# A change to a kernel

A Trainium2 kernel in raw Bass. Each change is traced through the code before it is run; then its result is given, and at the end why.

## The inputs

The reference program's inputs, by name, type and shape:

~~~text
L0_attn_hidden_states: float32 [4, 256, 512]
L0_attn_Wq: float32 [4096, 512]
L0_attn_Wk: float32 [1024, 512]
L0_attn_Wv: float32 [1024, 512]
L0_attn_Wo: float32 [512, 4096]
L0_attn_Wg: float32 [4096, 512]
L0_attn_Win: float32 [32, 512]
L0_attn_dt_bias: float32 [32]
L0_attn_A_log_bias: float32 [32]
L0_attn_gnorm_w: float32 [128]
L0_ffn_w_gate: float32 [1376, 512]
L0_ffn_w_up: float32 [1376, 512]
L0_ffn_w_down: float32 [512, 1376]
L0_c: float32 [4, 512]
L0_wmod: float32 [512, 3072]
~~~

## The kernel

This version passes the check below. Parts that the changes do not touch are left out, as marked.

~~~python
import math
from contextlib import ExitStack
import concourse.bass as bass
from concourse import mybir
ALU = mybir.AluOpType
ACT = mybir.ActivationFunctionType
F32 = mybir.dt.float32
F32R = mybir.dt.float32r
P = 128
B, L, HID = 4, 256, 512
H, KVH, D = 32, 8, 128
CHUNK = 128
# ... lines 13 to 19 left out
HALF = B * L // 2
assert CHUNK == P and D == P and CPB == 2 and HALF == 512 and GRP == 4 and NT == 8
C_ID, C_COST, C_SINT, C_COS, C_SIN, C_TRI, C_SEL, C_END = 0, 128, 384, 640, 896, 1152, 1280, 1288
LANE = 32
# ... lines 24 to 35 stand in the diff
D_FIRST = 3
SERIES, INNER = (13, 11, 9, 7, 5, 3), 3
CHAIN_ABS = 3
# ... lines 39 to 43 left out
SA, CA, GA, SB, CB, GB = range(6)
MODS = (SA, CA, GA, GB, SB, CB)
def split_hi(engine, hi, full):
    return engine.tensor_copy(hi, full)
def split_lo(engine, lo, full, hi):
    return engine.tensor_tensor(lo, full, hi.bitcast(F32), ALU.subtract)
# ... lines 50 to 53 left out
def build(nc, x_in, cT_in, wmod_in, wq_in, wg_in, wkv_in, wo_in, win_in, rows_in, gnorm_in,
# ... lines 55 to 57 left out
    with ExitStack() as outer:
        place = {}
        def sb(name, shape, dt=F32, side=None):
            tensor = outer.enter_context(nc.sbuf_tensor(name, shape, dt, side=side))
            place[name] = nc.sbuf_top if side else nc.sbuf_base - 4 * math.prod(shape[1:])
# ... lines 63 to 77 left out
class Norm:
# ... lines 79 to 151 left out
    def vector_split(self, dve, t, with_lo=True):
# ... lines 153 to 155 left out
        if with_lo:
            dve.wait_ge(self.hi_done, t + 1)
            split_lo(self.nc.vector, lo, self.hf[:, t % self.hf_slots], hi).then_inc(self.lo_done, 1)
    def pool_split_lo(self, pool, t):
        hi, lo = self.hT_hi[:, :, t * P:(t + 1) * P], self.hT_lo[:, :, t * P:(t + 1) * P]
        pool.wait_ge(self.hi_done, t + 1)
        split_lo(self.nc.gpsimd, lo, self.hf[:, t % self.hf_slots], hi).then_inc(self.lo_done, 1)
def layer(nc, ctx, place, cst, x1, hT_hi, hT_lo, tok, modT, gnorm, ident, modrow, gT_dram,
          x_in, cT_in, wmod_in, wq_in, wg_in, wkv_in, wo_in, win_in, rows_in,
          gnorm_in, cst_in, wgu_in, wd_in, out, norm_rows, raw_pair):
    with ExitStack() as inner:
# ... lines 167 to 170 left out
        def over(name, shape, dt, address):
            return nc.alloc_sbuf_tensor_at(name, shape, dt, offset=address)
# ... lines 173 to 193 left out
        sq_parts = sb("sq_parts", [P, HALF], F32R)
        sq_top, sq_sum = sb("sq_top", [P // 2, HALF]), sb("sq_sum", [P // 2, HALF])
        prob_hi, prob_lo = (sb(n, [P, GRP, CHUNK], F32R) for n in ("prob_hi", "prob_lo"))
        rms = sb("rms", [P, HALF])
        z_hi, z_lo = sb("z_hi", [P, GRP, CHUNK], F32R), sb("z_lo", [P, GRP, CHUNK], F32R)
        sig = sb("sig", [P, HALF])
        q_cos, q_sin = sb("q_cos", [P, HALF]), sb("q_sin", [P, HALF])
        k_cos, k_sin = (q_cos[:, i * CPB * D:(i + 1) * CPB * D].rearrange("p (c d) -> p c d", c=CPB)
                        for i in range(2))
        ones = sb("ones_r", [P, P], F32R)
        eps_col = sb("eps_col", [P, 1])
        future = sb("future", [P, CHUNK])
        pairs = [ctx.enter_context(nc.psum_tensor(n, [P, 2, HALF], F32)) for n in ("ps_q_gt", "ps_kv_x")]
        ps_q, ps_g, ps_kv, ps_x = (pair[:, i] for pair in pairs for i in range(2))
        ps_s, ps_y, ps_ss, ps_o = (ps(n) for n in ("ps_s", "ps_y", "ps_ss", "ps_o"))
# ... lines 209 to 211 left out
        win, win_hi = (w[:].rearrange("p (k h) -> p k h", k=KT) for w in (q_cos, sq_parts))
# ... lines 213 to 217 left out
            raw_o[:, i // 2, i % 2 * NT * H:(i % 2 + 1) * NT * H].rearrange("p (t h) -> p t h", h=H)
            for i in range(6))
        zT = gT = [prob[0:H].rearrange("p h i -> p (h i)"), rms[0:H]]
# ... lines 221 to 227 stand in the diff
                          for i in range(2))
        ps_zT = ps_gT = [ps_x, ps_ss[:]]
        norm = Norm(ctx, nc, "1", norm_rows, x1, hT_hi, hT_lo, modT[:, 0], modT[:, 1], ident,
                    [ps_s, ps_y, ps_x, ps_ss], True, hf)
        grow = raw_o
# ... lines 233 to 239 stand in the diff
        hf2 = over("hf2", [P, 2, KT, L], F32, place["wg_hi"])
        xn2 = over("xn2", [P, 4, HID], F32, place["wg_lo"])
        prod = [raw[:].rearrange("p k d -> p (k d)") for raw in (raw_q, raw_g)]
        cells_of = {n: [place[n] + i * TILE for i in range(count)] for n, count in
                    (("sig", 1), ("q_cos", 1), ("q_sin", 1), ("wkv_lo", 2), ("wkv_hi", 2),
                     ("wo_lo", 4), ("wo_hi", 4), ("dec", 20))}
        qT_at, sg_at = ([place[n] + i * TILE for i in range(2 * GRP)] for n in ("qT", "sg"))
# ... lines 247 to 249 left out
        assert place["dec"] + 20 * TILE <= place["sig"] and place["q_sin"] == place["sig"] + 2 * TILE
        a_hi, a_lo = {}, {}
        for e, (i, it, half) in enumerate(FFN):
            a_hi[it, half] = over(f"a_hi{it}_{half}", [P, HALF], F32R, homes[2 * e])
            a_lo[it, half] = over(f"a_lo{it}_{half}", [P, HALF], F32R, homes[2 * e + 1])
        spare = homes[2 * len(FFN):]
        raw_d = [over(f"raw_d{i}", [P, HID], F32, at) for i, at in
                 enumerate(spare + [place["cst"] + 4 * C_COST + i * TILE for i in range(2)])]
        raw_d += [raw_w[i % 2][:, j:j + 2].rearrange("p k n -> p (k n)")
                  for i in (len(W_ORDER) - 2, len(W_ORDER) - 1) for j in (0, 2)]
        D_AT_ONCE = len(raw_d) - 4
        d_hi = [over(f"d_hi{i}", [P, HID], F32R, place["wg_hi"] + i * TILE) for i in range(D_FIRST)]
        d_lo = [over(f"d_lo{i}", [P, HID], F32R, place["wg_lo"] + i * TILE) for i in range(D_FIRST)]
# ... lines 263 to 266 left out
        res = [over(f"res{i}", [P, HID], F32, place[n] + D_FIRST * TILE)
# ... lines 268 to 289 left out
        s_ready = sem("s_ready")
        y_ready = sem("y_ready")
        x_ready = sem("x_ready")
        ss_ready = sem("ss_ready")
        o_ready = sem("o_ready")
# ... lines 295 to 297 left out
        rope_done = sem("rope_done")
# ... lines 299 to 306 left out
        kT_done = sem("kT_done")
# ... lines 308 to 314 left out
        plo_done = sem("plo_done")
        prob_done = sem("prob_done")
        sq_done = sem("sq_done")
        sqsum_done = sem("sqsum_done")
        sqhi_done = sem("sqhi_done")
        sqlo_done = sem("sqlo_done")
# ... lines 321 to 362 left out
        residual = [sem(f"residual_{n}") for n in ("pool", "dve")]
# ... lines 364 to 375 left out
        wlo_done = [sem(f"wlo_done_{n}") for n in ("pool", "dve")]
# ... lines 377 to 407 left out
        def scale_sum(engine, who, t):
            engine.tensor_tensor(x1[:, t], x1[:, t], grow[:, t // CPB], ALU.mult)\
                .then_inc(scaled[who], 1)
        def add_x(engine, queue, who, t, n):
            queue.wait_ge(scaled[who], n + 1)
            queue.wait_ge(xa_loaded[0 if t < 2 else 1 if t < 6 else 2], 16 * (2 if t < 2 else 1))
            engine.tensor_tensor(x1[:, t], x1[:, t], x_again[t], ALU.add).then_inc(residual[who], 1)
# ... lines 415 to 417 left out
        def _(sp):
# ... lines 419 to 456 left out
            for i in range(2):
                sp.wait_ge(gT_copied, i + 1)
                sp.dma_start(gT_dram[:, i * HALF:(i + 1) * HALF], gT[i]).then_inc(gT_stored, 16)
# ... lines 460 to 469 left out
            def step(g, t, project, next_batch, next_group):
                if t % 2 == 0 and next_batch:
                    sp.wait_ge(prob_done, g * 8 + (t + 1))
# ... lines 473 to 482 left out
            def load_w(i):
                sp.dma_start(raw_w[i % 2][:], wgu_in[W_ORDER[i]]).then_inc(w_loaded[i % 2], 16)
# ... lines 485 to 499 left out
                    sp.dma_start(qT[:, 0], x_in[2:6].rearrange("t p n -> p t n")).then_inc(xa_loaded[1], 16)
            groups(sp, step, between)
            step(KVH - 1, 4, False, True, False)
# ... lines 503 to 509 stand in the diff
            sp.wait_ge(residual[1], NT - POOL_TILES)
            sp.dma_start(grow[:].rearrange("p b n -> p (b n)"),
# ... lines 512 to 522 stand in the diff
            for t in range(NT):
                sp.wait_ge(res_done, t + 1)
                sp.dma_start(out[t], res[t % 2][:]).then_inc(out_stored[t % 2], 16)
# ... lines 526 to 528 left out
        def _(pe):
            def q_block(g, t, first=False):
# ... lines 531 to 535 left out
                for k in range(KT):
                    cut = slice(half * HALF, (half + 1) * HALF)
                    last = three_products(nc.tensor, ps_q, wq_hi[:, j, k], wq_lo[:, j, k],
                                          hT_hi[:, k, cut], hT_lo[:, k, cut], k == 0, k == KT - 1)
                last.then_inc(q_ready, 1)
            def g_block(g, t, k_from, k_to, first=False):
# ... lines 542 to 544 left out
                for k in range(k_from, k_to):
                    cut = slice(half * HALF, (half + 1) * HALF)
                    last = three_products(nc.tensor, ps_g, wg_hi[:, j, k], wg_lo[:, j, k],
# ... lines 548 to 550 left out
            def kv_chunk(g, b, c):
                bn = (b + 1) % B
                cut = slice((bn * CPB + c) * P, (bn * CPB + c + 1) * P)
                for k in range(KT):
                    last = three_products(nc.tensor, ps_kv[:, c * 2 * D:(c + 1) * 2 * D],
                                          hT_hi[:, k, cut], hT_lo[:, k, cut],
                                          wkv_hi[:, k], wkv_lo[:, k], k == 0, k == KT - 1)
                if c == CPB - 1:
                    last.then_inc(kv_ready, 1)
            def kv_batch(g, b):
                gw = g + 1 if b == B - 1 else g
                pe.wait_ge(kv_split, gw + 1)
                if b >= 0:
                    pe.wait_ge(kT_done, g * 4 + (b + 1))
# ... lines 565 to 572 left out
            def out_product(g, t):
# ... lines 574 to 582 left out
                last.then_inc(o_ready, 1)
            def mod_rows(m):
                pe.wait_ge(mod_loaded[m], 16)
                for k in range(KT):
                    nc.tensor.matmul(ps_rows[m][k * LANE:(k + 1) * LANE], silu_c[:, k], wmod[m][:, k],
                                     start=True, stop=True).then_inc(rows_ready, 1)
            def mod_turn(slot):
                pe.wait_ge(rows_copied, slot + 1)
                part = mod_part[slot % 2]
                for k in range(KT):
                    last = nc.tensor.matmul(ps_modT[:, slot, k], part[:, k * P:(k + 1) * P], sel[:, 0:B],
                                            start=True, stop=True)
                last.then_inc(mod_turned, 1)
# ... lines 596 to 609 left out
            def cumulative():
# ... lines 611 to 619 left out
                nc.tensor.matmul(ps_glast, ones[:].bitcast(F32), gdec, start=True, stop=True)\
# ... lines 621 to 624 left out
            mod_rows(SA)
            mod_rows(CA)
            mod_turn(0)
            mod_turn(1)
# ... lines 629 to 642 left out
            softplus_argument()
            pe.wait_ge(norm.hf_done, NT)
# ... lines 645 to 662 stand in the diff
            pe.wait_ge(late_modT_done, 2)
            def scores(g, t):
                b, c, half = t // 2, t % 2, t // 4
                pe.wait_ge(kT_done, g * 4 + (b + 1))
                pe.wait_ge(rope_done, g * 8 + (4 * half + 4))
                nc.tensor.matmul(ps_s[:].rearrange("p (h i) -> p h i", h=GRP),
                                 kT[:, b % 2, c * P:(c + 1) * P], qT[:, half, :, rows_of(t)],
                                 start=True, stop=True).then_inc(s_ready, 1)
            def y_product(g, t):
                b, c = t // 2, t % 2
                if c == 1:
                    pe.wait_ge(cross_done, g * 4 + (b + 1))
                    nc.tensor.matmul(ps_y[:], v[:, b % 2], cross[:].rearrange("p h i -> p (h i)"),
# ... lines 676 to 679 left out
                nc.tensor.matmul(ps_y[:], v_hi[:, b % 2, c], p_hi, start=c == 0, stop=False)
                nc.tensor.matmul(ps_y[:], v_lo[:, b % 2, c], p_hi, start=False, stop=False)
                pe.wait_ge(plo_done, g * 8 + (t + 1))
                nc.tensor.matmul(ps_y[:], v_hi[:, b % 2, c], p_lo, start=False, stop=True)\
# ... lines 684 to 689 left out
            def square_sum(g, t):
                pe.wait_ge(sqhi_done, g * 8 + (t + 1))
                pe.wait_ge(sqlo_done, g * 8 + (t + 1))
                nc.tensor.matmul(ps_ss[:], ones[:], sq_parts[:], start=True, stop=True)\
                    .then_inc(ss_ready, 1)
            def step(g, t, project, next_batch, next_group):
                b, c = t // 2, t % 2
                scores(g, t)
# ... lines 698 to 702 left out
                out_product(g, t)
# ... lines 704 to 708 left out
                    g_block(g, t, 2, KT)
                if c == 0 and next_batch:
# ... lines 711 to 721 stand in the diff
                if s == 1:
                    pe.wait_ge(hf2_done, 1)
                bank = (pairs[0], pairs[0], pairs[1], ps_s[:].unsqueeze(1), ps_y[:].unsqueeze(1))[s]
                for c in range(count):
                    for k in range(KT):
                        last = nc.tensor.transpose(bank[:, c, k * P:(k + 1) * P],
                                                   xn2[:, (first + c) % 4, k * P:(k + 1) * P], ident)
# ... lines 729 to 735 stand in the diff
                    pe.wait_ge(lo2_done[0], POOL_SETS)
                    pe.wait_ge(hf2_done, 2)
# ... lines 738 to 741 left out
                ffn_product(ps_g, i % 2, half, 0).then_inc(gate_ready, 1)
            def ffn_up(e):
                i, it, half = FFN[e]
                if e > 0:
                    pe.wait_ge(prod_done, e)
                ffn_product(ps_q, i % 2, half, 1).then_inc(up_ready, 1)
            def ffn_product(bank, s, half, u):
                cut, cols = slice(half * HALF, (half + 1) * HALF), slice(u * P, (u + 1) * P)
# ... lines 750 to 761 left out
            scores(g, 4)
            cross_scores(g, 4)
# ... lines 764 to 804 stand in the diff
            pe.wait_ge(alo_done, len(FFN))
            for k in range(IT):
# ... lines 807 to 814 left out
        def _(act):
            def swap(g, t, first=False):
# ... lines 817 to 819 left out
                nc.scalar.activation(q_sin[0:64], ps_q[64:128, :], ACT.Copy)
                nc.scalar.activation(q_sin[64:128], ps_q[0:64, :], ACT.Copy).then_inc(swap_done, 1)
            def exp_gate(g, t):
                act.wait_ge(g_ready, g * 8 + (t + 5))
                nc.scalar.activation(sig[:], ps_g, ACT.Exp, scale=-1.0).then_inc(esig_done, 1)
# ... lines 825 to 835 left out
            def decays(g, t):
# ... lines 837 to 845 left out
            def copy_v(g, b):
                act.wait_ge(kv_ready, g * 4 + (b + 2))
                ps_v = ps_kv.rearrange("p (c d) -> p c d", c=CPB)[:, :, D:2 * D]
                nc.scalar.activation(v[:, (b + 1) % 2], ps_v[:, 0], ACT.Copy)
                nc.scalar.activation(v_hi[:, (b + 1) % 2], ps_v, ACT.Copy).then_inc(v_done, 1)
            def round_squares(g, t):
                act.wait_ge(sqsum_done, g * 8 + (t + 1))
                nc.scalar.activation(sq_parts[0:64], sq_sum[:], ACT.Copy).then_inc(sqhi_done, 1)
            def copy_kT(g, b):
                act.wait_ge(kt_ready, g * 4 + (b + 2))
                nc.scalar.activation(kT[:, (b + 1) % 2], ps_kv[:, 0:CPB * P], ACT.Copy)\
                    .then_inc(kT_done, 1)
            def copy_rows(n):
                act.wait_ge(rows_ready, KT * (n + 1))
                if n >= 2:
                    act.wait_ge(mod_turned, n - 1)
                nc.scalar.activation(mod_part[n % 2], ps_rows[MODS[n]], ACT.Copy).then_inc(rows_copied, 1)
# ... lines 863 to 871 left out
            copy_rows(0)
            norm.scalar_rstd(act, 0)
            copy_rows(1)
# ... lines 875 to 877 left out
            nc.scalar.activation(modT[:, 0], ps_modT[:, 0], ACT.Copy).then_inc(modT_done, 1)
# ... lines 879 to 882 left out
                    norm.scalar_rstd(act, 1)
                norm.scalar_modulate(act, t)
# ... lines 885 to 903 stand in the diff
                        nc.scalar.activation(gT[i], ps_gT[i][0:H], ACT.Copy).then_inc(gT_copied, 1)
                        if i == 0:
                            act.wait_ge(cum_ready, 1)
                            nc.scalar.activation(tok[:, :, 0], ps_z, ACT.Copy, scale=-1.0)\
                                .then_inc(exp_done, 1)
                if t == -1:
                    decays(0, 0)
                sigmoid(0, t)
                if t == -4:
                    copy_kT(0, -1)
                    for i in range(2):
                        act.wait_ge(zT_ready, i + 1)
                        nc.scalar.activation(zT[i], ps_zT[i][0:H], ACT.Copy).then_inc(zT_copied, 1)
# ... lines 917 to 923 left out
            def squares(g, t):
                act.wait_ge(y_ready, g * 8 + (t + 1))
                nc.scalar.activation(sq_sum[:], ps_y[0:64], ACT.Square)
                nc.scalar.activation(sq_top[:], ps_y[64:128], ACT.Square).then_inc(sq_done, 1)
            def inverse_rms(g, t):
                act.wait_ge(ss_ready, g * 8 + (t + 1))
                nc.scalar.activation(rms[:], ps_ss[:], ACT.Ln, bias=eps_col[:], scale=1.0 / D)\
                    .then_inc(lnss_done, 1)
                act.wait_ge(lnss_done, g * 8 + (t + 1))
                nc.scalar.activation(rms[:], rms[:], ACT.Exp, scale=-0.5).then_inc(rms_done, 1)
            def split_head_hi(g, j):
                act.wait_ge(wh_loaded, g * 128 + 32 * (j + 1))
                nc.scalar.activation(wq_hi[:, j], raw_q[:], ACT.Copy)
                nc.scalar.activation(wg_hi[:, j], raw_g[:], ACT.Copy).then_inc(wh_hi_done, 1)
            def split_kv_hi(g):
                act.wait_ge(kv_loaded, g * 16 + 16)
                nc.scalar.activation(wkv_hi[:], raw_kv[:], ACT.Copy).then_inc(kv_hi_done, 1)
            def split_o_hi(g):
                act.wait_ge(o_ready, g * 8 + 1)
                act.wait_ge(wo_loaded, g * 16 + 16)
                nc.scalar.activation(wo_hi[:, 0:2], raw_o[:, 0:2], ACT.Copy).then_inc(wo_hi_done, 1)
            def split_late_o_hi(g):
                nc.scalar.activation(wo_hi[:, 2:4], raw_o[:, 2:4], ACT.Copy).then_inc(wo_late_hi, 1)
            def split_prob_hi(g, t):
                act.wait_ge(prob_done, g * 8 + (t + 1))
                nc.scalar.activation(prob_hi[:], prob[:], ACT.Copy).then_inc(phi_done, 1)
            def split_z_hi(g, t):
                act.wait_ge(z_done, g * 8 + (t + 1))
                nc.scalar.activation(z_hi[:], z[:], ACT.Copy).then_inc(zhi_done, 1)
            def step(g, t, project, next_batch, next_group):
# ... lines 954 to 961 left out
                if c == 1:
                    copy_kT(g, b)
                decays(g, t + 1)
# ... lines 965 to 969 left out
                if c == 0:
                    sigmoid(g, t)
                    copy_v(g, b)
                    inverse_rms(g, t)
                    split_prob_hi(g, t + 1)
                    split_z_hi(g, t)
                    exp_g(g, b)
                else:
                    inverse_rms(g, t)
                    split_prob_hi(g, t + 1)
                    split_z_hi(g, t)
# ... lines 981 to 991 stand in the diff
                    act.wait_ge(up_ready, LAST_OF[i - 2] + 1)
                nc.scalar.activation(w_hi[:, i % 2], raw_w[i % 2][:], ACT.Copy).then_inc(whi_done, 1)
            def ln_rstd(s):
                first, count = LN_SETS[s]
                span = slice(first, first + count)
                act.wait_ge(var2_done, s + 1)
                nc.scalar.activation(var[:, span], var[:, span], ACT.Ln).then_inc(lnvar2_done, 1)
                act.wait_ge(lnvar2_done, s + 1)
                nc.scalar.activation(rstd[:, span], var[:, span], ACT.Exp, scale=-0.5).then_inc(rstd2_done, 1)
            def ln_modulate(s):
                first, count = LN_SETS[s]
# ... lines 1003 to 1006 left out
                bank = (pairs[0], pairs[0], pairs[1], ps_s[:].unsqueeze(1), ps_y[:].unsqueeze(1))[s]
                for k in range(KT):
                    last = nc.scalar.activation(
                        hf2[:, s % 2, k, 0:count * P].rearrange("p (c i) -> p c i", c=count),
                        bank[:, 0:count, k * P:(k + 1) * P], ACT.Identity,
                        bias=modT[:, 2, k, b:b + 1], scale=modT[:, 3, k, b:b + 1])
                last.then_inc(hf2_done, 1)
            def ffn_exp(e):
                act.wait_ge(gate_ready, e + 1)
                if e >= 2:
                    act.wait_ge(alo_done, e - 1)
                nc.scalar.activation(prod[e % 2], ps_g, ACT.Exp, scale=-1.0).then_inc(fexp_done, 1)
# ... lines 1019 to 1023 left out
            def ffn_silu(e):
                act.wait_ge(gate_ready, e + 1)
                act.wait_ge(alo_done, e - 1)
                nc.scalar.activation(prod[e % 2], ps_g, ACT.Silu).then_inc(gate_used, 1)
            def ffn_hi(e):
                i, it, half = FFN[e]
                act.wait_ge(prod_done, e + 1)
                nc.scalar.activation(a_hi[it, half][:], prod[e % 2], ACT.Copy).then_inc(ahi_done, 1)
            def split_d_hi(k):
                act.wait_ge(d_loaded[0 if k < D_AT_ONCE else 1 + (k - D_AT_ONCE) // 2],
                            16 * D_AT_ONCE if k < D_AT_ONCE else 32)
                nc.scalar.activation(d_hi[k], raw_d[k][:] if k < D_AT_ONCE else raw_d[k], ACT.Copy)\
# ... lines 1036 to 1095 stand in the diff
                        split_d_hi(k)
            act.wait_ge(up_ready, len(FFN))
            for k in range(D_FIRST, IT):
                split_d_hi(k)
        @block.vector
        def _(dve):
# ... lines 1102 to 1105 left out
            def split_head_lo_g(g, j):
                dve.wait_ge(wh_hi_done, g * 4 + (j + 1))
                split_lo(nc.vector, wg_lo[:, j], raw_g[:], wg_hi[:, j])
            def split_head_lo_q(g, j):
                split_lo(nc.vector, wq_lo[:, j], raw_q[:], wq_hi[:, j]).then_inc(wh_split, 1)
# ... lines 1111 to 1117 left out
            def split_kv_lo(g):
                dve.wait_ge(kv_hi_done, g + 1)
                split_lo(nc.vector, wkv_lo[:], raw_kv[:], wkv_hi[:]).then_inc(kv_split, 1)
            def split_o_lo(g):
                dve.wait_ge(wo_hi_done, g + 1)
                split_lo(nc.vector, wo_lo[:, 0:2], raw_o[:, 0:2], wo_hi[:, 0:2]).then_inc(wo_split, 1)
            def copy_scalars(g, b, first=False):
                t0 = (b + 1) % B * CPB
                if first:
                    dve.wait_ge(chain, CHAIN_END)
                nc.vector.tensor_copy(scal[:, t0:t0 + CPB],
                                      tok[:, t0:t0 + CPB, :, group_slice(g, b, GRP)])\
                    .then_inc(scal_done, 1)
            def split_v_lo(g, b):
# ... lines 1132 to 1134 left out
                split_lo(nc.vector, v_lo[:, bn % 2], ps_v, v_hi[:, bn % 2]).then_inc(vlo_done, 1)
# ... lines 1136 to 1169 left out
            def add_out(g, t):
                dve.wait_ge(o_ready, g * 8 + (t + 1))
                nc.vector.tensor_tensor(x1[:, (t - 1) % NT], x1[:, (t - 1) % NT], ps_o[:], ALU.add)\
                    .then_inc(sums_done, 1)
# ... lines 1174 to 1265 left out
            for t in range(4, NT):
                norm.vector_split(dve, t, False)
                if t == 4:
# ... lines 1269 to 1271 left out
                    split_lo(nc.vector, win_lo[:], win, win_hi).then_inc(win_split, 1)
# ... lines 1273 to 1314 left out
            def probabilities(g, t):
                tile = t % NT
                dve.wait_ge(s_ready, g * 8 + (t + 1))
                dve.wait_ge(dec_done, g * 8 + (t + 1))
                for h in range(GRP):
                    last = nc.vector.scalar_tensor_tensor(
                        prob[:, h], ps_s[:, h * P:(h + 1) * P], scal[:, tile, 1, h:h + 1],
                        dec[:, tile // 2 % 2, h, tile % 2], ALU.mult, ALU.mult)
                last.then_inc(prob_done, 1)
# ... lines 1324 to 1332 left out
            def sum_squares(g, t):
                dve.wait_ge(sq_done, g * 8 + (t + 1))
                nc.vector.tensor_tensor(sq_sum[:], sq_sum[:], sq_top[:], ALU.add).then_inc(sqsum_done, 1)
            def gated_y(g, t):
# ... lines 1337 to 1341 left out
                dve.wait_ge(sqhi_done, g * 8 + (t + 1))
                split_lo(nc.vector, sq_parts[64:128], sq_sum[:], sq_parts[0:64]).then_inc(sqlo_done, 1)
            def split_prob_lo(g, t, tail=False):
                if tail:
                    dve.wait_ge(prob_done, g * 8 + (t + 1))
                    split_hi(nc.vector, prob_hi[:], prob[:]).then_inc(phi_done, 1)
                dve.wait_ge(phi_done, g * 8 + (t + 1))
                split_lo(nc.vector, prob_lo[:], prob[:], prob_hi[:]).then_inc(plo_done, 1)
            def normed_z(g, t):
                dve.wait_ge(zz_done, g * 8 + (t + 1))
                dve.wait_ge(rms_done, g * 8 + (t + 1))
                nc.vector.tensor_tensor(z[:], z[:], rms[:].rearrange("p (h i) -> p h i", h=GRP),
                                        ALU.mult).then_inc(z_done, 1)
            def split_z_lo(g, t):
                dve.wait_ge(zhi_done, g * 8 + (t + 2))
                split_lo(nc.vector, z_lo[:], z[:], z_hi[:]).then_inc(zlo_done, 1)
            def step(g, t, project, next_batch, next_group):
# ... lines 1359 to 1370 left out
                add_out(g, t)
# ... lines 1372 to 1376 left out
                if c == 0:
                    copy_scalars(g, b)
# ... lines 1379 to 1382 left out
                probabilities(g, t + 1)
                if c == 1:
                    cap(g, t)
# ... lines 1386 to 1395 stand in the diff
                dve.wait_ge(sg_done, g * 8 + 8)
                nc.vector.tensor_tensor(z[:], ps_y[:].rearrange("p (h i) -> p h i", h=GRP),
                                        sg[:, 1, :, rows_of(t)], ALU.mult).then_inc(zz_done, 1)
            def ln_stats(t):
                if t < POOL_TILES:
                    dve.wait_ge(residual[0], t + 1)
                else:
                    dve.wait_ge(residual[1], t - POOL_TILES + 1)
                nc.vector.bn_stats(stats[:, t], x1[:, t]).then_inc(stats2_done, 1)
                dve.wait_ge(stats2_done, t + 1)
                nc.vector.bn_aggr(mv[:, t], stats[:, t]).then_inc(mv2_done, 1)
            def ln_variance(s):
                first, count = LN_SETS[s]
                span = slice(first, first + count)
                dve.wait_ge(mv2_done, first + count)
                nc.vector.tensor_scalar(var[:, span], mv[:, span, 1], EPS, None, ALU.add).then_inc(var2_done, 1)
            def ln_normalise(s):
                first, count = LN_SETS[s]
                dve.wait_ge(rstd2_done, s + 1)
                if s >= 2:
                    dve.wait_ge(turned2, s - 1)
                for t in range(first, first + count):
                    nc.vector.tensor_scalar(xn2[:, t % 4], x1[:, t], mv[:, t, 0:1], rstd[:, t:t + 1],
                                            ALU.subtract, ALU.mult).then_inc(xn2_done, 1)
            def ln_cut(s):
                first, count = LN_SETS[s]
                return slice(first * P, (first + count) * P), hf2[:, s % 2, :, 0:count * P]
            def ln_hi(s):
                at, full = ln_cut(s)
                dve.wait_ge(hf2_done, s + 1)
                if s >= 2:
                    dve.wait_ge(kv_ready, KVH * B)
                split_hi(nc.vector, hT_hi[:, :, at], full).then_inc(hi2_done, 1)
            def ln_lo(s):
                at, full = ln_cut(s)
                dve.wait_ge(hi2_done, s + 1)
                split_lo(nc.vector, hT_lo[:, :, at], full, hT_hi[:, :, at]).then_inc(lo2_done[1], 1)
            def split_w_lo(i):
                dve.wait_ge(whi_done, i + 1)
                split_lo(nc.vector, w_lo[:, i % 2], raw_w[i % 2][:], w_hi[:, i % 2]).then_inc(wlo_done[1], 1)
            def ffn_cap(e):
                dve.wait_ge(fexp_done, e + 1)
                nc.vector.tensor_scalar(prod[e % 2], prod[e % 2], EXP_CAP, None, ALU.min)\
                    .then_inc(fcap_done, 1)
            def ffn_gated(e):
                dve.wait_ge(fsig_done, e + 1)
                nc.vector.tensor_tensor(prod[e % 2], ps_g, prod[e % 2], ALU.mult).then_inc(gate_used, 1)
            def ffn_prod(e):
                dve.wait_ge(gate_used, e + 1)
                dve.wait_ge(up_ready, e + 1)
                nc.vector.tensor_tensor(prod[e % 2], ps_q, prod[e % 2], ALU.mult).then_inc(prod_done, 1)
            def ffn_lo(e):
                i, it, half = FFN[e]
                dve.wait_ge(ahi_done, e + 1)
                split_lo(nc.vector, a_lo[it, half][:], prod[e % 2], a_hi[it, half][:]).then_inc(alo_done, 1)
            def split_d_lo(k):
                dve.wait_ge(dhi_done, k + 1)
                split_lo(nc.vector, d_lo[k], raw_d[k][:] if k < D_AT_ONCE else raw_d[k], d_hi[k])\
                    .then_inc(dlo_done, 1)
            probabilities(0, 0)
# ... lines 1456 to 1543 stand in the diff
                    for k in range(D_FIRST):
                        split_d_lo(k)
            for k in range(D_FIRST, IT):
# ... lines 1547 to 1557 left out
        def _(pool):
# ... lines 1559 to 1564 left out
            def split_late_o(g):
                pool.wait_ge(wo_late_hi, g + 1)
                split_lo(nc.gpsimd, wo_lo[:, 2:4], raw_o[:, 2:4], wo_hi[:, 2:4]).then_inc(wo_late, 1)
# ... lines 1568 to 1574 left out
            nc.gpsimd.memset(ones[:].bitcast(F32), 1.0).then_inc(ones_done, 1)
# ... lines 1576 to 1600 left out
            def residual_tile(t):
                pool.wait_ge(sums_done, KVH * NT - (NT - 1) + t + 1)
                pool.wait_ge(ga_loaded, 16)
                scale_sum(nc.gpsimd, 0, t)
                add_x(nc.gpsimd, pool, 0, t, t)
            def split_w_lo(i):
                pool.wait_ge(whi_done, i + 1)
                split_lo(nc.gpsimd, w_lo[:, i % 2], raw_w[i % 2][:], w_hi[:, i % 2]).then_inc(wlo_done[0], 1)
            def ln_lo(s):
                first, count = LN_SETS[s]
                at, full = slice(first * P, (first + count) * P), hf2[:, s % 2, :, 0:count * P]
                pool.wait_ge(hi2_done, s + 1)
                split_lo(nc.gpsimd, hT_lo[:, :, at], full, hT_hi[:, :, at]).then_inc(lo2_done[0], 1)
            def between(t):
                if t in (2, 3):
                    residual_tile(t - 2)
            groups(pool, step, between)
            residual_tile(2)
# ... lines 1619 to 1628 stand in the diff
def constants():
    import numpy as np
# ... lines 1631 to 1633 left out
    cst[:, C_TRI:C_TRI + P] = np.triu(np.ones((P, P)))
# ... lines 1635 to 1681 left out
~~~

## The check

Each version is built for the chip and then run in the instruction-level simulator with its race detector on. The run must end, and the outputs must be finite and agree with the reference within bounds. A version can fail by a data race, a semaphore race, a deadlock, NaN or inf, wrong values, a read of memory that it has not written, or a refusal by the build. The simulator fills memory that was never written with NaN and refuses most reads of bytes that still belong to an earlier tile.

## Change 1, to the kernel above

~~~diff
--- before.py
+++ after.py
@@ -24,12 +24,13 @@
 EXP_CAP = 1e18
 MASKED = -1e30
 POOL_TILES = 7
-FIRST_W = 3
+FIRST_W = 2
 W_ORDER = list(range(IT)) + list(range(FIRST_W))
 FFN = [(i, it, half) for i, it in enumerate(W_ORDER)
        for half in ((0,) if i < FIRST_W else (1,) if i >= IT else (0, 1))]
 LAST_OF = {i: max(e for e, f in enumerate(FFN) if f[0] == i) for i in range(len(W_ORDER))}
-EARLY_E = FIRST_W + 1
+EARLY_E = 3
+POOL_W = 3
 TILE = 4 * HID
 LN_SETS = ((0, 2), (2, 2), (4, 2), (6, 1), (7, 1))
 POOL_SETS = 2
@@ -221,7 +222,7 @@
         tri = cross[:, 0]
         hf = dec[:, 1].rearrange("p (s h) c i -> p s (h c) i", s=2)
         wmod = {SA: qT[:, 1], CA: sg[:, 1], SB: x1[:, 0:4], CB: x1[:, 4:8], GA: qT[:, 1], GB: sg[:, 1]}
-        ps_rows = {SA: ps_q, CA: ps_g, SB: ps_y[:], CB: ps_y[:], GA: ps_y[:], GB: ps_y[:]}
+        ps_rows = {SA: ps_q, CA: ps_g, SB: ps_y[:], CB: ps_kv, GA: ps_y[:], GB: ps_kv}
         mod_part = [part[:].rearrange("p h i -> p (h i)") for part in (z, expg)]
         ps_modT = ps_s[:, 0:6 * KT * B].rearrange("p (m k b) -> p m k b", m=6, k=KT)
         ps_z, ps_glast = (ps_o[:, i * NT * H:(i + 1) * NT * H].rearrange("p (t h) -> p t h", h=H)
@@ -233,7 +234,6 @@
         x_again = [raw[:].rearrange("p k d -> p (k d)") for raw in (raw_q, raw_g)] \
             + [qT[:, 0, i] for i in range(GRP)] + [sg[:, 0, i] for i in range(2)]
         sq_whole = over("sq_whole", [P, HALF], F32, place["sq_sum"])
-        sq_low = over("sq_low", [P, HALF], F32R, place["sq_top"])
         w_hi, w_lo = (over(n, [P, 2, KT, 2 * P], F32R, place[at])
                       for n, at in (("wgu_hi", "wq_hi"), ("wgu_lo", "wq_lo")))
         raw_w = [raw_pair, over("raw_gu", [P, KT, 2 * P], F32, place["sg"] + 2 * TILE)]
@@ -503,7 +503,7 @@
             sp.wait_ge(zz_done, (KVH - 1) * 8 + 4)
             load_w(1)
             sp.dma_start(sg[:, 0, 0:2], x_in[6:8].rearrange("t p n -> p t n")).then_inc(xa_loaded[2], 16)
-            for i in range(2, FIRST_W + 2):
+            for i in range(2, POOL_W + 2):
                 sp.wait_ge(wlo_done[0], i - 1)
                 load_w(i)
             sp.wait_ge(residual[0], POOL_TILES)
@@ -512,11 +512,11 @@
                          modrow[1].partition_broadcast(P)).then_inc(gb_loaded, 16)
             for k in range(D_AT_ONCE):
                 sp.dma_start(raw_d[k][:], wd_in[k]).then_inc(d_loaded[0], 16)
-            for i in range(FIRST_W + 2, len(W_ORDER)):
-                sp.wait_ge(wlo_done[1], i - 1 - FIRST_W)
+            for i in range(POOL_W + 2, len(W_ORDER)):
+                sp.wait_ge(wlo_done[1], i - 1 - POOL_W)
                 load_w(i)
             for j in range(2):
-                sp.wait_ge(wlo_done[1], len(W_ORDER) - 1 + j - FIRST_W)
+                sp.wait_ge(wlo_done[1], len(W_ORDER) - 1 + j - POOL_W)
                 for k in range(2):
                     sp.dma_start(raw_d[D_AT_ONCE + 2 * j + k], wd_in[D_AT_ONCE + 2 * j + k])\
                         .then_inc(d_loaded[1 + j], 16)
@@ -645,18 +645,19 @@
             mod_rows(GA)
             q_block(0, -3)
             softplus_turn()
-            mod_turn(2)
+            pe.wait_ge(kT_done, 1)
             mod_rows(GB)
             g_block(0, -3, 0, KT)
+            mod_turn(2)
+            mod_rows(SB)
             q_block(0, -2)
             mod_turn(3)
-            mod_rows(SB)
+            mod_rows(CB)
             g_block(0, -2, 0, KT)
             pe.wait_ge(ones_done, 1)
             cumulative()
             pe.wait_ge(guard, 2)
             mod_turn(4)
-            mod_rows(CB)
             q_block(0, -1)
             mod_turn(5)
             g_block(0, -1, 0, KT)
@@ -711,11 +712,10 @@
                     kv_batch(g, b)
                 square_sum(g, t)
             def square_sum_whole(g, t):
-                pe.wait_ge(sqhi_done, g * 8 + (t + 1))
+                pe.wait_ge(sq_done, g * 8 + (t + 1))
                 pe.wait_ge(lnss_done, g * 8 + t)
-                nc.tensor.matmul(ps_ss[:], ones[:], sq_parts[:], start=True, stop=False)
-                pe.wait_ge(sqlo_done, g * 8 + (t + 1))
-                nc.tensor.matmul(ps_ss[:], ones[:], sq_low[:], start=False, stop=True).then_inc(ss_ready, 1)
+                nc.tensor.matmul(ps_ss[:], ones[:].bitcast(F32), sq_whole[:], start=True, stop=True)\
+                    .then_inc(ss_ready, 1)
             def ln_turn(s):
                 first, count = LN_SETS[s]
                 pe.wait_ge(xn2_done, first + count)
@@ -729,7 +729,7 @@
                 last.then_inc(turned2, 1)
             def ffn_gate(e):
                 i, it, half = FFN[e]
-                who, count = (0, i + 1) if i < FIRST_W else (1, i + 1 - FIRST_W)
+                who, count = (0, i + 1) if i < POOL_W else (1, i + 1 - POOL_W)
                 pe.wait_ge(whi_done, i + 1)
                 pe.wait_ge(wlo_done[who], count)
                 if half == 0:
@@ -764,41 +764,39 @@
             pe.wait_ge(kv_split, KVH)
             pe.wait_ge(kT_done, g * 4 + 3)
             kv_chunk(g, 2, 0)
+            kv_chunk(g, 2, 1)
             y_product(g, 4)
-            kv_chunk(g, 2, 1)
+            scores(g, 5)
             out_product(g, 4)
-            scores(g, 5)
             square_sum_whole(g, 4)
             pe.wait_ge(zz_done, g * 8 + 5)
             y_product(g, 5)
+            ln_turn(0)
+            square_sum_whole(g, 5)
             k_turn(g, 2)
-            out_product(g, 5)
-            square_sum_whole(g, 5)
-            ln_turn(0)
             scores(g, 6)
             cross_scores(g, 6)
+            out_product(g, 5)
             ln_turn(1)
+            scores(g, 7)
             pe.wait_ge(zz_done, g * 8 + 6)
             y_product(g, 6)
             out_product(g, 6)
-            scores(g, 7)
             square_sum_whole(g, 6)
-            ffn_gate(0)
             pe.wait_ge(zz_done, g * 8 + 7)
             y_product(g, 7)
+            ffn_gate(0)
             ffn_up(0)
+            square_sum_whole(g, 7)
             out_product(g, 7)
-            square_sum_whole(g, 7)
+            ffn_gate(1)
+            out_product(g, 8)
+            ffn_up(1)
             ln_turn(2)
-            ffn_gate(1)
-            ffn_up(1)
-            out_product(g, 8)
+            ln_turn(3)
             ffn_gate(2)
-            ln_turn(3)
+            ln_turn(4)
             ffn_up(2)
-            ffn_gate(3)
-            ln_turn(4)
-            ffn_up(3)
             for e in range(EARLY_E, len(FFN)):
                 ffn_gate(e)
                 ffn_up(e)
@@ -885,19 +883,14 @@
             for t in range(-4, 0):
                 if t == -4:
                     copy_v(0, -1)
-                if t == -1:
-                    copy_rows(5)
                 swap(0, t, t == -4)
-                if t == -3:
-                    copy_rows(2)
-                if t == -2:
-                    copy_rows(4)
+                if t in (-3, -2):
+                    copy_rows(2 * t + 8)
+                    copy_rows(2 * t + 9)
                 if t == -1:
                     act.wait_ge(mod_turned, 6)
                     exp_g(0, -1)
                 exp_gate(0, t)
-                if t == -3:
-                    copy_rows(3)
                 if t == -2:
                     for i in range(2):
                         act.wait_ge(gT_ready, i + 1)
@@ -981,11 +974,8 @@
                     sigmoid(g, t)
             def squares_whole(g, t):
                 act.wait_ge(y_ready, g * 8 + (t + 1))
-                act.wait_ge(sqlo_done, g * 8 + t)
+                act.wait_ge(ss_ready, g * 8 + t)
                 nc.scalar.activation(sq_whole[:], ps_y[:], ACT.Square).then_inc(sq_done, 1)
-                act.wait_ge(sq_done, g * 8 + (t + 1))
-                act.wait_ge(ss_ready, g * 8 + t)
-                nc.scalar.activation(sq_parts[:], sq_whole[:], ACT.Copy).then_inc(sqhi_done, 1)
             def split_w_hi(i):
                 act.wait_ge(w_loaded[i % 2], 16 * (i // 2 + 1))
                 if i >= 2:
@@ -1036,60 +1026,55 @@
                     .then_inc(dhi_done, 1)
             groups(act, step, lambda t: None)
             g = KVH - 1
-            act.wait_ge(residual[0], 2)
+            split_w_hi(0)
+            copy_v(g, 2)
+            decays(g, 5)
             squares_whole(g, 4)
-            decays(g, 5)
-            copy_v(g, 2)
-            split_w_hi(0)
+            ln_rstd(0)
+            split_w_hi(1)
+            split_prob_hi(g, 5)
             inverse_rms(g, 4)
-            split_prob_hi(g, 5)
             exp_g(g, 2)
+            squares_whole(g, 5)
+            ln_modulate(0)
+            copy_kT(g, 2)
             split_z_hi(g, 4)
-            ln_rstd(0)
-            squares_whole(g, 5)
-            copy_kT(g, 2)
-            inverse_rms(g, 5)
-            split_z_hi(g, 5)
-            ln_modulate(0)
             ln_rstd(1)
             decays(g, 6)
+            inverse_rms(g, 5)
+            decays(g, 7)
             split_prob_hi(g, 6)
+            split_z_hi(g, 5)
             ln_modulate(1)
             squares_whole(g, 6)
-            decays(g, 7)
-            split_w_hi(1)
+            split_prob_hi(g, 7)
             inverse_rms(g, 6)
-            split_prob_hi(g, 7)
             split_z_hi(g, 6)
             ffn_exp(0)
             squares_whole(g, 7)
             ffn_sigmoid(0)
+            ln_rstd(2)
+            split_w_hi(2)
             inverse_rms(g, 7)
+            ffn_hi(0)
             split_z_hi(g, 7)
-            ln_rstd(2)
-            ffn_hi(0)
-            ln_modulate(2)
-            split_w_hi(2)
             ffn_exp(1)
             ffn_sigmoid(1)
+            ln_rstd(3)
             ffn_hi(1)
+            ln_modulate(2)
+            ln_rstd(4)
+            ln_modulate(3)
+            ffn_exp(2)
+            ln_modulate(4)
             split_w_hi(3)
-            ln_rstd(3)
-            ffn_exp(2)
             ffn_sigmoid(2)
-            ln_modulate(3)
-            ln_rstd(4)
             ffn_hi(2)
-            ln_modulate(4)
-            for e in range(FIRST_W, len(FFN)):
+            for e in range(EARLY_E, len(FFN)):
                 i, it, half = FFN[e]
                 ffn_silu(e)
-                if e == LAST_OF[i] and i + 2 < len(W_ORDER) and i >= FIRST_W - 1:
-                    pass
-                if e > FIRST_W and e == LAST_OF[i - 1] + 1 and i + 1 < len(W_ORDER):
+                if e > EARLY_E and e == LAST_OF[i - 1] + 1 and i + 1 < len(W_ORDER):
                     split_w_hi(i + 1)
-                if e == FIRST_W:
-                    split_w_hi(FIRST_W + 1)
                 ffn_hi(e)
                 if e == len(FFN) - 4:
                     for k in range(D_FIRST):
@@ -1386,10 +1371,6 @@
                 normed_z(g, t)
                 split_prob_lo(g, t + 1)
                 split_z_lo(g, t)
-            def square_rest(g, t):
-                dve.wait_ge(sqhi_done, g * 8 + (t + 1))
-                dve.wait_ge(ss_ready, g * 8 + t)
-                split_lo(nc.vector, sq_low[:], sq_whole[:], sq_parts[:]).then_inc(sqlo_done, 1)
             def gate_y(g, t):
                 dve.wait_ge(sq_done, g * 8 + (t + 1))
                 dve.wait_ge(zlo_done, g * 8 + (t + 1))
@@ -1456,88 +1437,82 @@
             split_prob_lo(0, 0, True)
             groups(dve, step, lambda t: None)
             g = KVH - 1
+            ln_stats(0)
             gate(g, 3)
+            ln_stats(1)
+            gate_y(g, 4)
+            ln_variance(0)
+            probabilities(g, 5)
+            add_out(g, 4)
             cross_probabilities(g, 4)
-            square_rest(g, 4)
-            gate_y(g, 4)
-            copy_scalars(g, 2)
-            add_out(g, 4)
-            probabilities(g, 5)
-            ln_stats(0)
-            ln_stats(1)
-            ln_variance(0)
-            normed_z(g, 4)
             split_prob_lo(g, 5)
-            split_z_lo(g, 4)
+            ln_normalise(0)
             split_v_lo(g, 2)
             rotate_k(g, 2, 4)
-            ln_normalise(0)
-            square_rest(g, 5)
+            ln_stats(2)
+            normed_z(g, 4)
+            copy_scalars(g, 2)
+            ln_stats(3)
+            ln_hi(0)
+            ln_variance(1)
+            split_z_lo(g, 4)
+            ln_normalise(1)
             gate_y(g, 5)
+            probabilities(g, 6)
+            normed_z(g, 5)
             add_out(g, 5)
-            ln_stats(2)
-            ln_stats(3)
-            ln_variance(1)
-            normed_z(g, 5)
+            split_prob_lo(g, 6)
             split_z_lo(g, 5)
-            ln_normalise(1)
-            ln_hi(0)
+            probabilities(g, 7)
+            ln_hi(1)
+            gate_y(g, 6)
             cross_probabilities(g, 6)
-            probabilities(g, 6)
-            split_prob_lo(g, 6)
-            ln_hi(1)
-            square_rest(g, 6)
-            gate_y(g, 6)
             add_out(g, 6)
-            probabilities(g, 7)
+            split_prob_lo(g, 7)
+            ln_stats(4)
             normed_z(g, 6)
-            split_prob_lo(g, 7)
+            ln_stats(5)
+            ln_variance(2)
             split_z_lo(g, 6)
             ffn_cap(0)
-            square_rest(g, 7)
             gate_y(g, 7)
             ffn_gated(0)
+            ln_normalise(2)
+            ffn_prod(0)
+            normed_z(g, 7)
+            ffn_lo(0)
             add_out(g, 7)
-            ln_stats(4)
-            ln_stats(5)
-            ln_variance(2)
-            normed_z(g, 7)
             split_z_lo(g, 7)
-            ffn_prod(0)
-            ln_normalise(2)
-            ffn_lo(0)
             ffn_cap(1)
+            ln_stats(6)
+            ln_variance(3)
             ffn_gated(1)
             add_out(g, 8)
             dve.wait_ge(sums_done, KVH * NT + 1)
             dve.wait_ge(ga_loaded, 16)
             scale_sum(nc.vector, 1, NT - 1)
             add_x(nc.vector, dve, 1, NT - 1, 0)
-            ln_hi(2)
-            ln_lo(2)
-            ln_stats(6)
-            ln_variance(3)
+            ffn_prod(1)
+            ln_normalise(3)
             ln_stats(7)
             ln_variance(4)
-            ffn_prod(1)
-            ln_normalise(3)
             ffn_lo(1)
-            split_w_lo(3)
-            ffn_cap(2)
+            ln_hi(2)
             ln_normalise(4)
-            ffn_gated(2)
-            ffn_prod(2)
+            ln_lo(2)
             ln_hi(3)
             ln_lo(3)
-            ffn_lo(2)
+            ffn_cap(2)
             ln_hi(4)
             ln_lo(4)
-            for e in range(FIRST_W, len(FFN)):
+            ffn_gated(2)
+            split_w_lo(3)
+            ffn_prod(2)
+            ffn_lo(2)
+            for e in range(EARLY_E, len(FFN)):
                 i, it, half = FFN[e]
                 ffn_prod(e)
-                if e == FIRST_W:
-                    split_w_lo(FIRST_W + 1)
-                elif e == LAST_OF[i - 1] + 1 and i + 1 < len(W_ORDER):
+                if e > EARLY_E and e == LAST_OF[i - 1] + 1 and i + 1 < len(W_ORDER):
                     split_w_lo(i + 1)
                 ffn_lo(e)
                 if e == len(FFN) - 4:
@@ -1619,10 +1594,10 @@
             split_w_lo(0)
             residual_tile(3)
             mask(KVH - 1, 2)
+            split_w_lo(1)
             ln_lo(0)
+            residual_tile(4)
             ln_lo(1)
-            split_w_lo(1)
-            residual_tile(4)
             residual_tile(5)
             split_w_lo(2)
             residual_tile(6)
~~~

### Trace

1. The hunks in order.
- Constants: `FIRST_W` 3 to 2, `EARLY_E` 3, new `POOL_W = 3`; `FIRST_W` sets `W_ORDER`, `FFN` and `LAST_OF`.
- `ps_rows`: CB and GB go from `ps_y` to `ps_kv`.
- `sq_low` is removed.
- SP weight loads count `wlo_done` by `POOL_W`.
- PE prologue: order of `mod_rows`/`mod_turn`, new wait `kT_done` 1.
- `square_sum_whole`: one fp32 matmul on `sq_whole`.
- `ffn_gate`: `POOL_W` picks the `wlo_done` semaphore.
- PE tail order: `ps_s`, `ps_y`, `ps_ss`, `ps_o`, `ps_kv`, FFN banks.
- ACT prologue: `copy_rows` placement.
- `squares_whole`: waits `ss_ready`, no rounding copy.
- ACT tail order.
- DVE: `square_rest` removed, tail order.
- Pool: `split_w_lo(1)` and `residual_tile(4)` move earlier.

2. Weight counts. Pool splits w 0, 1, 2 and DVE splits from 3. `ffn_gate` takes `(0, i + 1) if i < POOL_W`, else `(1, i + 1 - POOL_W)`: w 2 waits `wlo_done[0]` 3, w 3 waits `wlo_done[1]` 1. SP loads w 2..4 after Pool counts 1..3 and w 5 after `wlo_done[1]` 1. Both sides match. With `FIRST_W = 2`, entries 0 and 1 are half 0 of w 0 and w 1, and e=2 and e=3 are the halves of w 2. The loop from e=3 skips `split_w_hi` at e=3, and w 3 is split by hand on ACT and DVE. Consistent.

3. Prologue: does `mod_rows(GB)` overwrite `ps_kv` before its readers finish? `pe.wait_ge(kT_done, 1)` follows `copy_kT(0, -1)`, the last ACT reader. `copy_v` is earlier on ACT. `split_v_lo` reads the same bank on DVE, and its place in the prologue is left out. The key transposes that feed `copy_kT` also write columns 0 to 255, part of which is V of chunk 0, so an unfinished V read would already be exposed there; the ordering lines are left out. `mod_rows(CB)` comes after `mod_turn(3)`, whose `rows_copied` 4 means GB has been copied. `mod_rows(SB)` comes after `mod_turn(2)` with `rows_copied` 3, so GA has left `ps_y`. The next batch into `ps_kv` comes after `mod_turn(5)`, which waits for six copies.

4. Does the prologue hang? ACT at t=-3 runs `swap`, then `copy_rows(2)` (`rows_ready` 12) and `copy_rows(3)` (`rows_ready` 16, `mod_turned` 2); PE issues GA, `q_block(0, -3)` and GB before anything that needs them. At t=-2, `copy_rows(4)` needs `mod_turned` 3 and `copy_rows(5)` needs 4; PE issues turns 2 and 3 before CB. The SP loads of SB and CB are in lines left out. No cycle shows in the printed lines.

5. Squares. `sq_whole` lies on `sq_sum`. For t=4, `squares_whole` waits `ss_ready` 60, which follows `sqlo_done` 60, the DVE read of `sq_sum`. For t=5..7, `ss_ready` g*8+t means the previous matmul has read `sq_whole`. `ps_ss` is guarded by `lnss_done`. Both operands are fp32: `ones` through `bitcast(F32)` as in `cumulative`, and `sq_whole`. `sq_done` still rises once a tile. This closes.

6. PE tail against `ps_s`. `scores` waits only `kT_done` and `rope_done`; its body is printed whole. It writes all of `ps_s` with `start=True`. The reader is DVE `probabilities(g, t)`. What keeps `scores(g, t+1)` behind `probabilities(g, t)`?
- t=4 to 5: `y_product(g, 4)` stands before `scores(g, 5)`. It needs `plo_done` for tile 4, after `phi_done`, after `prob_done`. Closed.
- t=5 to 6: `y_product(g, 5)` stands before `scores(g, 6)`. Closed.
- t=6 to 7: PE now runs `scores(g, 6)`, `cross_scores(g, 6)`, `out_product(g, 5)`, `ln_turn(1)`, `scores(g, 7)`, and only then `y_product(g, 6)`. The old order had `y_product(g, 6)` before `scores(g, 7)`.

7. Can another wait stand in for it? `ln_turn(1)` waits `xn2_done` 4 and `hf2_done` 1. `xn2_done` 4 comes from `ln_normalise(1)`, and the DVE order is `split_z_lo(g, 4)`, `ln_normalise(1)`, `gate_y(g, 5)`, `probabilities(g, 6)`. The reader stands after the signal. `hf2_done` 1 comes from `ln_modulate(0)`, earlier still. `out_product(g, 5)` has waits left out, but tile 4's operands are ready at `split_z_lo(g, 4)`. A wait there on tile 5's add, `add_out(g, 5)`, would need its own `o_ready`. `kT_done` g*4+4 comes from `copy_kT(g, 2)`, before `split_z_hi(g, 4)` on ACT, so it also precedes the reader. Nothing printed orders the read of `ps_s` by `probabilities(g, 6)` before the write by `scores(g, 7)`. The Trainium skill's PSUM page says that TensorE and VectorE on one bank and quadrant at once raise a collision, and that the guard must go by bank. If PE is early, tile 6 also reads tile 7's scores.

8. A second place is `z_hi`, a single buffer. `out_product(g, t)` reads tile t-1 (`add_out` writes `(t - 1) % NT`), and `split_z_hi(g, t)` waits only `z_done`. In `step`, PE puts `out_product(g, t)` before `square_sum(g, t)`, and DVE puts `add_out` before `normed_z`; either one protects `z_hi`.

9. For t=5 both are reversed. PE has `square_sum_whole(g, 5)`, `k_turn`, `scores(g, 6)`, `cross_scores(g, 6)`, then `out_product(g, 5)`. DVE has `normed_z(g, 5)` before `add_out(g, 5)`. ACT has `inverse_rms(g, 5)`, `decays(g, 7)`, `split_prob_hi(g, 6)`, `split_z_hi(g, 5)`. `split_prob_hi(g, 6)` needs only `scores(g, 6)`. So tile 5 can be written to `z_hi` while `out_product(g, 5)` reads tile 4.

10. For t=7 it recurs: `square_sum_whole(g, 7)` precedes `out_product(g, 7)`, and `normed_z(g, 7)` precedes `add_out(g, 7)`. The intervening `ffn_hi(0)` depends on `ffn_up(0)`, which is also ahead of the product. For t=4 and t=6 the old order holds. `z_lo` is safe at t=5 because `add_out(g, 5)` precedes `split_z_lo(g, 5)`.

11. Other tail buffers. `rms`: `inverse_rms(5)`, (6) and (7) each stand behind `split_z_hi` of the previous tile, so its reader is finished. `prob_hi`: splits 5, 6 and 7 each follow `squares_whole` of the previous tile, hence `y_ready`. `z`: each `gate_y` follows the previous `split_z_lo` on DVE and waits for its `zlo_done`. These close.

12. Does the tail hang first? DVE stops at `ln_hi(0)` for `hf2_done` 1, which needs `ln_turn(0)`, which needs `y_product(g, 5)`; its inputs (`plo_done` 5, `zz_done` 5, the cross product) come from DVE work issued earlier. `split_z_lo(g, 4)` needs `split_z_hi(g, 4)`, behind `copy_kT(g, 2)` and `k_turn`, whose predecessor `square_sum_whole(g, 5)` needs only `squares_whole(5)` and `inverse_rms(4)`. No cycle appears.

13. Weighing. The build operands look legal and the counts agree. The first fault by program position is an unordered pair on `z_hi` or `ps_s` around tiles 5 to 7. The `ps_s` pair rests on fully printed waits and leaves the PE write with no guard; `z_hi` lacks one twice. Both are missing orderings between engines, which a race detector should report before any value comparison. The forecast is a data race, with wrong values as the less likely form.

Verdict before the run: it fails with a data race (chance of passing: 6 in 100).

### Result

The version failed with a data race.

~~~text
PsumBankConflict: PSUM bank conflict (core 0): PE WRITE(ps_s) and the earlier DVE READ(ps_s) both use PSUM bank 4, partitions 0-31, and nothing orders them: the earlier instruction is DVE instruction #1423 and engine PE is only synchronized with DVE instructions through #1418.
Prior Instruction I-4438 : DVE TensorScalarPtr out=[dt.float32@prob_set+384:[[512, 128], [1, 128]]] in=[dt.float32@ps_s_set+384:[[512, 128], [1, 128]], dt.float32@scal_set+79:[[96, 128], [1, 1]], dt.float32@dec_set+1792:[[2048, 128], [1, 128]]] op0=AluOpType.mult reverse0=False op1=AluOpType.mult reverse1=False apply_transpose=False is_tensor_scalar_addr=False is_scalar_tensor_tensor=True is_tensor_tensor_scan=False negate_second_output=False  update:S[prob_done]++1
Current Instruction I-1636 :  PE Matmult wait:S[rope_done]>=64 out=[dt.float32@ps_s_set:[[512, 128], [1, 512]]] in=[dt.float32@qT_set+2432:[[4096, 128], [512, 4], [1, 128]], dt.float32@kT_set+384:[[512, 128], [1, 128]]] start_tensor_calc=True stop_tensor_calc=True tile_size=(128, 128) tile_position=(0, 0)  update:S[s_ready]++1
~~~

## Trying a fix

Step 6 found it: the DVE read with `scal_set+79` and `dec_set+1792` is head 3 of `probabilities(g, 6)`, and the PE write with `kT_set+384` is `scores(g, 7)`. PE needs a wait for `prob_done` 63. The `z_hi` reuse of steps 8 to 10 gets an `o_ready` wait.

~~~diff
--- before.py
+++ after.py
@@ -779,4 +779,5 @@
             out_product(g, 5)
             ln_turn(1)
+            pe.wait_ge(prob_done, g * 8 + 7)
             scores(g, 7)
             pe.wait_ge(zz_done, g * 8 + 6)
@@ -943,4 +944,5 @@
             def split_z_hi(g, t):
                 act.wait_ge(z_done, g * 8 + (t + 1))
+                act.wait_ge(o_ready, g * 8 + (t + 1))
                 nc.scalar.activation(z_hi[:], z[:], ACT.Copy).then_inc(zhi_done, 1)
             def step(g, t, project, next_batch, next_group):
~~~

`prob_done` 63 comes from the last head of tile 6, which needs only `scores(g, 6)`; count 64 needs `scores(g, 7)` itself, so neither hang nor miscount follows. `o_ready` t + 1 ends the product that reads the previous `z_hi`; by its own waits in the tail that product needs only the previous split, and in `step` the DVE already waits for it before `z_done`. The remaining risk is a hidden fault in left-out lines: the prologue's `ps_kv`, or the homes of the early FFN tiles. Chance of passing: 77 in 100.

The patched version failed with a data race.

~~~text
RaceCondition: Single-core race (core 0)
WRITE(prob) without proper synchronization with prior op READ(prob) which is DVE instruction #1426, but this WRITE is only synchronized with DVE instructions through #1424.
Prior Instruction I-4462 : DVE TensorTensor wait:S[phi_done]>=63 out=[dt.float32r@prob_lo_set:[[512, 128], [1, 512]]] in=[dt.float32@prob_set:[[512, 128], [1, 512]], dt.float32@prob_hi_set:[[512, 128], [1, 512]]] op=AluOpType.subtract  update:S[plo_done]++1
[cut]
~~~

### A second try, on top of the first

The reported `ps_s` race is gone, but the patch fell short: `prob_done` 63 covers the bank's reader only. The message is cut before the writer. Its read, DVE #1426 with `phi_done` 63, is `split_prob_lo(g, 6)`; the next write of `prob` is `probabilities(g, 7)`. DVE tail order from #1423, the last head of tile 6, gives `normed_z(g, 5)` as #1424, `add_out(g, 5)` as #1425, then the read. The `zhi_done` wait of `split_z_lo(g, 5)` reaches back only to #1424 through `z_done`, and `s_ready` 64 now reaches back only to #1423. Formerly `y_product(g, 6)` waited for `plo_done` 63 ahead of `scores(g, 7)`, and `s_ready` 64 carried that. One PE wait for `plo_done` 63 orders both reuses, since it follows `phi_done` 63 and `prob_done` 63; it replaces the earlier wait. Tiles 5 and 6 still have `y_product` first.

~~~diff
--- before.py
+++ after.py
@@ -779,5 +779,5 @@
             out_product(g, 5)
             ln_turn(1)
-            pe.wait_ge(prob_done, g * 8 + 7)
+            pe.wait_ge(plo_done, g * 8 + 7)
             scores(g, 7)
             pe.wait_ge(zz_done, g * 8 + 6)
~~~

`s_ready` 64 now carries DVE #1426, so both the bank and `prob` are free before tile 7. No cycle follows: `split_prob_lo(g, 6)` needs `out_product(g, 5)`, already issued on PE, and `split_prob_hi(g, 6)`, which precedes the new `o_ready` wait on ACT. Count 64 of `plo_done` needs `scores(g, 7)`, so the wait cannot miscount. What remains is a later fault in the FFN buffers or in left-out waits that these races hid. Chance of passing: 77 in 100.

The patched version passed the check.

The run confirms that PE's `plo_done` 63 orders both reuses, and the patch cures them; the patched version was not run on a chip. It gives up overlap of `scores(g, 7)` with `split_prob_lo(g, 6)`. The `o_ready` hunk is not proven by itself, and in `step` it repeats an order already there. The first try's "needs only `scores(g, 6)`" is false: `probabilities(g, 6)` also waits for `dec_done` 63. Its "that product needs only the previous split" rests on lines of `out_product` that are left out. In the second try, the `o_ready` wait that stands after `split_prob_hi(g, 6)` is that of `split_z_hi(g, 5)`. The wait of `split_z_hi(g, 4)` stands before it and needs `out_product(g, 4)`, which PE issued earlier.

## Why change 1 failed

Two engines' accesses to one PSUM bank and quadrant must be ordered; the message and the Trainium skill's PSUM page say so. Before the change, `y_product(g, 6)` stood ahead of `scores(g, 7)`, and its `pe.wait_ge(plo_done, g * 8 + (t + 1))` came after the last DVE read of the bank. The change puts `scores(g, 7)` first, and its own waits cover only `kT_done` and `rope_done`.

The second fault has its own rule: the check does not take program order on DVE as order between a read and a later write of one buffer. The write needs a semaphore chain back to the read, or an explicit drain between the two, even on the same engine. The old PE order supplied it by the way, because `s_ready` followed `plo_done`. Ordering the bank's reader alone left that chain short. The cut message does not name the writer; `probabilities(g, 7)` is read from the DVE order. The run shows that the check asks for this chain, not that a chip would spoil `prob` without it.

By the PSUM page, overlap on a chip raises `PSUM_COLLISION` and spoils the reads. An early write of `ps_s` also replaces tile 6's scores. A chip can be harmed by the `ps_s` fault (not run).

The trace in hindsight. The forecast was right. Step 6 decided it, and step 7 ruled out the printed stand-ins.

Step 7, "tile 5's add": `add_out(g, 5)` adds into `x1` tile 4, by `(t - 1) % NT`.

Step 9, "needs only `scores(g, 6)`": `split_prob_hi(g, 6)` waits for `prob_done` 63, and `probabilities(g, 6)` also waits for `dec_done` 63 and its DVE turn.

Step 11 checks `prob_hi` but not `prob`, whose reuse by `probabilities(g, 7)` lost its order through the same move.

Step 12, "`plo_done` 5, `zz_done` 5": the counts are `g * 8 + 6` = 62 and `g * 8 + 5` = 61.

None of these moves the finding on `ps_s`. The runs do not show the `z_hi` fault of steps 8 to 10, and the lines in which `out_product` reads `z_hi` are left out; the patched version adds the missing order with `act.wait_ge(o_ready, g * 8 + (t + 1))` in `split_z_hi`. Steps 3, 4, 7 and 8 touched left-out lines.

To carry over. When a hand-ordered tail moves a matmul that refills a single PSUM bank ahead of a product, check whether that product's wait was what kept the refill behind the other engine's last read of the bank, and whether the matmul's own signal carried that wait on to a later reuse of another buffer.
